# A change to a kernel

A Trainium2 kernel in raw Bass. Each change is traced through the code before it is run; then its result is given, and at the end why.

## The inputs

From the reference program:

~~~python
kernel_name = 'mk_sandwich_d1_jaxref_r8_a56e11'
_drawn_inputs = setup_inputs
def setup_inputs(seed: int=0):
    np.random.seed(seed)
    _w = jnp.asarray
    def _L0_attn_setup():
        import jax, jax.numpy as jnp
        import numpy as np
        DIM = 128
        BATCH = 4
        SEQ = 512
        key = jax.random.key(seed)
        ks = jax.random.split(key, 5)
        s = 1.0 / np.sqrt(DIM)
        x = jax.random.normal(ks[0], (BATCH, SEQ, DIM), dtype=jnp.float32)
        W_in = jax.random.uniform(ks[1], (DIM, DIM), jnp.float32, -s, s)
        b_in = jax.random.uniform(ks[2], (DIM,), jnp.float32, -s, s)
        W_out = jax.random.uniform(ks[3], (DIM, DIM), jnp.float32, -s, s)
        b_out = jax.random.uniform(ks[4], (DIM,), jnp.float32, -s, s)
        decay = jnp.float32(0.25)
        mix = jnp.float32(0.5)
        return {'x': x, 'W_in': W_in, 'b_in': b_in, 'W_out': W_out, 'b_out': b_out, 'decay': decay, 'mix': mix}
    _L0_attn_in = _L0_attn_setup()
    def _L0_ffn_setup():
        import jax, jax.numpy as jnp
        import numpy as np
        E = 8
        TOPK = 2
        D = 128
        F = 512
        B, S = (2, 64)
        def _gmm(x, W, expert_onehot):
            return jnp.einsum('te,td,edf->tf', expert_onehot, x, W)
        key = jax.random.key(seed)
        k1, k2, k3, k4, k5 = jax.random.split(key, 5)
        scale_d = 1.0 / np.sqrt(D)
        scale_f = 1.0 / np.sqrt(F)
        return {'inputs': jax.random.normal(k1, (B, S, D), jnp.float32), 'gate_kernel': jax.random.normal(k2, (D, E), jnp.float32) * scale_d, 'w0': jax.random.normal(k3, (E, D, F), jnp.float32) * scale_d, 'w1': jax.random.normal(k4, (E, D, F), jnp.float32) * scale_d, 'wo': jax.random.normal(k5, (E, F, D), jnp.float32) * scale_f}
    _L0_ffn_in = _L0_ffn_setup()
    _d = {'L0_attn_x': _L0_attn_in['x'], 'L0_attn_W_in': _L0_attn_in['W_in'], 'L0_attn_b_in': _L0_attn_in['b_in'], 'L0_attn_W_out': _L0_attn_in['W_out'], 'L0_attn_b_out': _L0_attn_in['b_out'], 'L0_attn_decay': _L0_attn_in['decay'], 'L0_attn_mix': _L0_attn_in['mix'], 'L0_ffn_gate_kernel': _L0_ffn_in['gate_kernel'], 'L0_ffn_w0': _L0_ffn_in['w0'], 'L0_ffn_w1': _L0_ffn_in['w1'], 'L0_ffn_wo': _L0_ffn_in['wo']}
    _x0 = _d['L0_attn_x']
    _d['L0_attn_x'] = jax.random.normal(jax.random.fold_in(jax.random.key(seed), 1), (8, 512, 128), dtype=_x0.dtype)
    del _x0
    return _d
def setup_inputs(seed=0):
    import zlib
    import numpy as np
    out = dict(_drawn_inputs(seed))
    spreads = {}
    factors = {}
    for name, (base, spread) in spreads.items():
        noise = np.random.default_rng([zlib.crc32(name.encode()), seed]).standard_normal(out[name].shape)
        drawn = base * np.exp(spread * noise) if base else spread * noise
        out[name] = jnp.asarray(drawn.astype(out[name].dtype))
    for name, factor in factors.items():
        out[name] = (out[name] * factor).astype(out[name].dtype)
    return out
~~~

## The kernel

This version passes the check below. Parts that the changes do not touch are left out, as marked.

~~~python
from contextlib import ExitStack
import concourse.bass as bass
from concourse import mybir
F32 = mybir.dt.float32
F32R = mybir.dt.float32r
BF16 = mybir.dt.bfloat16
I32 = mybir.dt.int32
U32 = mybir.dt.uint32
ALU = mybir.AluOpType
ACT = mybir.ActivationFunctionType
AX = mybir.AxisListType
P = 128
B, S, D = 8, 512, 128
E, F, K = 8, 512, 2
T = B * S
G = S // P
FC = F // P
EPS = 1e-5
REGION = T + P
ROW = D + 2
UNROLL = 8
UNROLL_PE = 16
TILES = T * K // P + E - 1
LEAD = -TILES % UNROLL
LEAD_PE = -TILES % UNROLL_PE
SPARE = TILES - T * K // P
NO_PAIR = 2 * K * T
WCOLS = E * F
W_CHUNKS = WCOLS // D
BIAS_ROWS = 96
Y_SLOTS = 4
def sandwich_kernel(nc, x_in, w_in_in, b_in_in, w_out_in, b_out_in, decay_in, mix_in,
                    gate_in, w0_in, w1_in, wo_in, out):
    ctx = ExitStack()
    with ctx:
        def sb(name, shape, dt=F32):
            return ctx.enter_context(nc.sbuf_tensor("sb_" + name, shape, dt))
        def sem(name):
            return ctx.enter_context(nc.semaphore(name))
        def pair(name, shape, dt=F32):
            return [sb(f"{name}{n}", shape, dt) for n in range(2)]
        expert_rows = nc.dram_tensor("expert_rows", [E * REGION + SPARE * P, ROW], F32)
        pair_rows = nc.dram_tensor("pair_rows", [T * K, D], F32)
        x = sb("x", [P, B * G, D])
        w_raw = sb("w_raw", [P, 3 * WCOLS])
# ... lines 46 to 66 left out
        eps = sb("eps", [P, 1])
# ... lines 68 to 71 left out
        token2_i = sb("token2_i", [P, B * G], I32)
# ... lines 73 to 97 left out
        weight = sb("weight", [P, K, B * G])
        denom = sb("denom", [P, B * G])
        weight0_square = sb("weight0_square", [P, B * G])
# ... lines 101 to 113 left out
        y_rows = [early[:, UNROLL * ROW + n * D:UNROLL * ROW + (n + 1) * D]
                  for n in range(Y_SLOTS)]
        x_hi, x_lo = pair("x_hi", [P, P], F32R), pair("x_lo", [P, P], F32R)
        gatedT = pair("gatedT", [P, F])
        silu = [w_raw[:, n * F:(n + 1) * F] for n in (0, 1)]
        gated = [w_raw[:, n * F:(n + 1) * F] for n in (2, 3)]
        y_pair = [sb(f"y_pair{n}", [P, 1], I32) for n in range(Y_SLOTS)]
        pairs_in = w_raw[:, WCOLS:WCOLS + B * G * K * D].rearrange(
            "p (b j k d) -> p b j k d", b=B, j=G, k=K)
        normed4 = [w_raw[:, n * G * D:(n + 1) * G * D].rearrange(
            "p (j d) -> p j d", j=G) for n in (4, 5)]
        scaled_var = pair("scaled_var", [P, G])
        inv4 = pair("inv4_", [P, G])
        stats4, mv4 = pair("stats4_", [P, G, 6]), pair("mv4_", [P, G, 2])
        sd4, rs4, nm4 = pair("sd4_", [P, G]), pair("rs4_", [P, G]), pair("nm4_", [P, G])
        bank = [ctx.enter_context(nc.psum_tensor(f"bank{n}", [P, 512], F32)) for n in range(8)]
        p_xn1T, p_hidden, p_xn2T, p_gate, p_rank = bank[:5]
        p_attn = bank[5:7]
        p_xeT, p_l1, p_l2, p_gatedT = bank[:4]
        p_y = bank[4:6]
        s_x = [sem("x_batch0_in"), sem("x_batch1_in"), sem("x_batch2_in"), sem("x_rest_in")]
        s_small, s_bias_in = sem("small_in"), sem("bias_in")
        s_w_in = [sem("w0_in"), sem("w1_in"), sem("wo_in")]
        s_w_hi = [sem("w0_hi"), sem("w1_hi")]
        s_w_lo = [sem("w0_lo"), sem("w1_lo")]
        s_pool_const, s_pool_step, s_const = sem("pool_const"), sem("pool_step"), sem("const")
        s_wT_ps, s_wT = sem("wT_ps"), sem("wT")
        s_apart = sem("waited_apart")
        names_a = ("stats1 mv1 sd1 rs1 xn1 xn1T_ps shifted mixed hidden_ps hidden states attn_ps "
                   "nm1 nm3 stats2 mv2 sd2 rs2 nm2 normed2 x1 stats3 mv3 sd3 rs3 xn2 "
                   "xn2T_ps xn2T gate_ps gap top8 choice choice_f onehot taken total "
                   "rank_ps rank place4 place")
        a = {n: sem("a_" + n) for n in names_a.split()}
        s_sent = [sem("rows_sent_even"), sem("rows_sent_odd")]
        s_count_ps, s_b, s_table, s_pads = sem("count_ps"), sem("b_step"), sem("table"), sem("pads")
        s_exp = sem("exp")
        names_c = "xeT_ps x_hi x_lo l1_ps l2_ps silu gated gatedT_ps gatedT y_ps y"
        c = {n: sem("c_" + n) for n in names_c.split()}
        s_rows_in = [sem(f"tile_in{n}") for n in range(UNROLL)]
        s_y_sent = [sem(f"y_sent{n}") for n in range(Y_SLOTS)]
        names_d = "weighed m stats mv scaled sd inv rs nm normed out"
        d = {n: sem("d_" + n) for n in names_d.split()}
        s_pairs_in = [sem("pairs_in_even"), sem("pairs_in_odd")]
        s_out = sem("out_written")
        def wait(eng, s, value):
            if not (isinstance(value, int) and value <= 0):
                eng.wait_ge(s, value)
        def wait_apart(eng, s, value):
            eng.wait_ge(s, value).then_inc(s_apart, 1)
        def in_range(n, count):
            return not isinstance(n, int) or 0 <= n < count
        def steps_of(*steps):
            for step, b, n in steps:
                if in_range(b, B):
                    step(b, n)
        def rounds_of_a(eng, a_round):
            for i in (-2, -1, 0, 1):
                a_round(i, i % 2)
            with eng.Fori(2, B - 3, 2) as i:
                for r in (0, 1):
                    a_round(i + r, r)
            for i in range(B - 2, B + 2):
                a_round(i, i % 2)
        def rounds_of_d(eng, a_round):
            for i in (0, 1, 2):
                a_round(i, i % 2)
            with eng.Fori(3, B - 2, 2) as i:
                for r in (0, 1):
                    a_round(i + r, 1 - r)
            for i in (B - 1, B):
                a_round(i, i % 2)
        def rounds_of_tiles(eng, a_round, unroll=UNROLL, lead=LEAD):
            for r in range(unroll - lead):
                a_round(0, r)
            with eng.Fori(unroll, TILES + lead - unroll + 1, unroll) as base:
                for r in range(-lead, unroll - lead):
                    a_round(base, r)
            for r in range(-lead, 3 - lead):
                a_round(TILES + lead, r)
        def chunks_of(n):
            return slice(n * W_CHUNKS, (n + 1) * W_CHUNKS)
        def subtract_hi(eng, n):
            return eng.tensor_tensor(w_parts[:, chunks_of(n), 1, :], w_raw_chunks[:, chunks_of(n)],
                                     w_parts[:, chunks_of(n), 0, :].bitcast(F32), ALU.subtract)
        def x_tile(b):
            return lambda j: x[:, bass.ds(b * G + j, 1), :].rearrange("p o d -> p (o d)")
        def y_of(b, k):
            return pairs_in[:, bass.ds(b, 1), :, k, :].rearrange("p o j d -> p (o j) d")
        def m_tile(b):
            return lambda j: pairs_in[:, bass.ds(b, 1), j, 0, :].rearrange("p o d -> p (o d)")
        def tiles_of(t, b):
            return t[:, bass.ds(b * G, G)]
        def pad_experts(eng, first_expert):
            eng.wait_ge(s_b, 2)
            for e in range(first_expert, E, 2):
                first = eng.value_load(pad_start_i[0:1, e:e + 1], min_val=e * REGION,
                                       max_val=e * REGION + T)
                eng.dma_start(expert_rows[bass.ds(first, P), :], pad_row[:]).then_inc(s_pads, 16)
        block = ctx.enter_context(nc.Block())
        @block.sync
        def _(sp):
            tokens = x_in.rearrange("b (j p) d -> p (b j) d", p=P)
            sp.dma_start(x[:, 0:G], tokens[:, 0:G]).then_inc(s_x[0], 16)
            sp.dma_start(gate[:], gate_in).then_inc(s_small, 16)
            sp.dma_start(b_rows[:], b_out_in.rearrange("(o n) -> o n", o=1).broadcast_to(
                [BIAS_ROWS, D])).then_inc(s_bias_in, 16)
            sp.dma_start(x[:, G:2 * G], tokens[:, G:2 * G]).then_inc(s_x[1], 16)
            sp.wait_ge(s_small, 16 * 6)
            sp.dma_start(x[:, 2 * G:3 * G], tokens[:, 2 * G:3 * G]).then_inc(s_x[2], 16)
            sp.dma_start(x[:, 3 * G:], tokens[:, 3 * G:]).then_inc(s_x[3], 16)
            for n, w in enumerate((w0_in, w1_in)):
                sp.dma_start(w_raw[:, n * WCOLS:(n + 1) * WCOLS].rearrange(
                    "p (e f) -> p e f", e=E), w.rearrange("e d f -> d e f")
                             ).then_inc(s_w_in[n], 16)
            sp.dma_start(w_raw[:, 2 * WCOLS:].rearrange("p (e c n) -> p e c n", e=E, c=FC),
                         wo_in.rearrange("e (c p) n -> p e c n", p=P)).then_inc(s_w_in[2], 16)
            pad_experts(sp, 0)
            sp.wait_ge(s_table, 1)
            def first_row(t):
                return sp.value_load(tile_row_i[0:1, bass.ds(t, 1)], min_val=0,
                                     max_val=E * REGION + (SPARE - 1) * P)
            def load_tile(first, r):
                sp.dma_start(taken_rows[r][:],
                             expert_rows[bass.ds(first, P), :]).then_inc(s_rows_in[r], 16)
            ahead = [first_row(r) for r in range(4)]
            sp.wait_ge(s_pads, 16 * E)
            sp.wait_ge(s_sent[0], 16 * K * G * (B // 2))
            sp.wait_ge(s_sent[1], 16 * K * G * (B // 2) + 16 * SPARE)
            for r in range(UNROLL):
                load_tile(ahead[r] if r < len(ahead) else first_row(r), r)
            for r in range(UNROLL - LEAD):
                sp.wait_ge(c["y"], r + 1)
                load_tile(first_row(UNROLL + r), r)
            with sp.Fori(2 * UNROLL, TILES + LEAD - UNROLL + 1, UNROLL) as base:
                for r in range(-LEAD, UNROLL - LEAD):
                    sp.wait_ge(c["y"], base + (r - UNROLL + 1))
                    load_tile(first_row(base + r), r % UNROLL)
            for n in range(Y_SLOTS):
                sp.wait_ge(s_y_sent[n], 16 * len(range(n, TILES, Y_SLOTS)))
            pairs = pair_rows[:].rearrange("(b j p k) d -> b p j k d", b=B, p=P, k=K)
            def load_pairs(b, par):
                sp.dma_start(pairs_in[:, bass.ds(b, 1)].rearrange("p o j k d -> p (o j k d)"),
                             pairs[bass.ds(b, 1)].rearrange("o p j k d -> (o p) j k d")
                             ).then_inc(s_pairs_in[par], 16)
            for b in (0, 1):
                load_pairs(b, b)
            with sp.Fori(2, B - 1, 2) as b:
                for r in (0, 1):
                    sp.wait_ge(s_pairs_in[r], 8 * b)
                    load_pairs(b + r, r)
            results = out.rearrange("b (j p) d -> b p j d", p=P)
            with sp.Fori(0, B) as b:
                sp.wait_ge(d["out"], b + 1)
                sp.dma_start(results[bass.ds(b, 1)].rearrange("o p j d -> (o p) j d"),
                             tiles_of(x, b)).then_inc(s_out, 16)
            sp.wait_ge(s_out, 16 * B)
        @block.gpsimd
        def _(pool):
            pool.memset(ident[:], 0.0)
            pool.memset(before_b[:], 1.0)
            pool.memset(ones_f[:], 1.0)
            pool.memset(ones_b[:], 1.0)
            pool.memset(pad_row[:], 0.0).then_inc(s_pool_step, 1)
            pool.wait_ge(s_pool_step, 1)
            pool.affine_select(out=ident[:], in_=ident[:], compare_op=ALU.not_equal, fill=1.0,
                               base=0, pattern=[[-1, P]], channel_multiplier=1)
            pool.affine_select(out=before_b[:], in_=before_b[:], compare_op=ALU.is_gt, fill=0.0,
                               base=0, pattern=[[1, P]], channel_multiplier=-1)
            pool.memset(pad_row[:, D:D + 1], float(NO_PAIR))
            pool.iota(expert_i[:], pattern=[[1, E]], base=0, channel_multiplier=0)
            pool.iota(token2_i[:], pattern=[[2 * P, B * G]], base=0, channel_multiplier=2)
            pool.iota(tile_i[:], pattern=[[1, TILES]], base=0,
                      channel_multiplier=0).then_inc(s_pool_const, 1)
            pool.wait_ge(s_pool_const, 1)
            for n in range(SPARE):
                first = E * REGION + n * P
                pool.dma_start(expert_rows[first:first + P, :], pad_row[:]).then_inc(s_sent[1], 16)
            pool.wait_ge(s_w_hi[0], 1)
            subtract_hi(pool, 0).then_inc(s_w_lo[0], 1)
            def a_round(i, par):
                b = i - 2
                if in_range(b, B):
                    wait_apart(pool, a["place"], b + 1)
                    for j in range(G):
                        for k in range(K):
                            pool.indirect_dma_start(
                                expert_rows[:, :],
                                bass.IndirectOffsetOnAxis(ap=place[par][:, k, j:j + 1], axis=0),
                                row[par][:, j, :], None).then_inc(s_sent[par], 16)
            rounds_of_a(pool, a_round)
            def c_round(base, r):
                t = base + (r - 3)
                if in_range(t, TILES):
                    slot = (r - 3) % Y_SLOTS
                    wait_apart(pool, c["y"], t + 1)
                    pool.indirect_dma_start(
                        pair_rows[:, :],
                        bass.IndirectOffsetOnAxis(ap=y_pair[slot][:, 0:1], axis=0),
                        y_rows[slot][:], None, bounds_check=T * K - 1,
                        oob_is_err=False).then_inc(s_y_sent[slot], 16)
            rounds_of_tiles(pool, c_round)
            pool.wait_ge(s_exp, 1)
            def weigh(b, par):
                pool.wait_ge(s_pairs_in[par], 8 * (b - par) + 16)
                rows = y_of(b, 1)
                pool.tensor_tensor(rows, rows, weight[:, 1, bass.ds(b * G, G), None].broadcast_to(
                    [P, G, D]), ALU.mult).then_inc(d["weighed"], 1)
            def add(b, par):
                pool.wait_ge(d["normed"], b + 1)
                pool.tensor_tensor(tiles_of(x, b), tiles_of(x, b), normed4[par],
                                   ALU.add).then_inc(d["out"], 1)
            for b in range(4):
                weigh(b, b % 2)
            with pool.Fori(0, B - 5, 2) as b:
                for r in (0, 1):
                    add(b + r, r)
                    weigh(b + (r + 4), r)
            for b in range(B - 4, B):
                add(b, b % 2)
        @block.scalar
        def _(act):
            for to, of in ((decay, decay_in), (mix, mix_in)):
                act.dma_start(to[:], of.rearrange("(o n) -> o n", o=1).broadcast_to(
                    [P, 1])).then_inc(s_small, 16)
            act.dma_start(w_in[:], w_in_in).then_inc(s_small, 16)
            act.dma_start(w_out[:], w_out_in).then_inc(s_small, 16)
            act.dma_start(b_in[:], b_in_in.rearrange("(p o) -> p o", o=1)).then_inc(s_small, 16)
            act.wait_ge(s_const, 1)
            def root(to, of, name_in, name_out):
                def step(b, n):
                    act.wait_ge(a[name_in], b + 1)
                    act.activation(to[n][:], of[n][:, :, 1], ACT.Sqrt,
                                   bias=eps[:]).then_inc(a[name_out], 1)
                return step
            def normalise(to, of, rs, nm, s_done):
                for j in range(G):
                    last = act.activation(to(j), of(j), ACT.Identity, scale=rs[:, j:j + 1],
                                          bias=nm[:, j:j + 1])
                last.then_inc(s_done, 1)
            root1, root2, root3 = (root(*of) for of in (
                (sd1, mv1, "mv1", "sd1"), (sd2, mv2, "mv2", "sd2"), (sd3, mv3, "mv3", "sd3")))
            def normalise1(b, n):
                act.wait_ge(a["nm1"], b + 1)
                normalise(lambda j: xn1[:, j, :], x_tile(b), rs1[n], nm1[n], a["xn1"])
            def shift(b, n):
                if isinstance(b, int) and b == 0:
                    act.wait_ge(s_const, 2)
                act.wait_ge(a["xn1T_ps"], b + 1)
                act.activation(shifted[:, 1:S], p_xn1T[:, 0:S - 1], ACT.Copy,
                               scale=one_minus_mix[:]).then_inc(a["shifted"], 1)
            def relu(b, n):
                act.wait_ge(a["hidden_ps"], b + 1)
                act.activation(hidden, p_hidden[:], ACT.Relu,
                               bias=b_in[:]).then_inc(a["hidden"], 1)
            def normalise2(b, n):
                act.wait_ge(a["nm2"], b + 1)
                normalise(lambda j: normed2[:, j, :], lambda j: p_attn[n][:, j * D:(j + 1) * D],
                          rs2[n], nm2[n], a["normed2"])
            def normalise3(b, n):
                if n:
                    wait(act, s_sent[1], 8 * K * G * (b - 1) + 16 * SPARE)
                else:
                    wait(act, s_sent[0], 8 * K * G * b)
                act.wait_ge(a["nm3"], b + 1)
                normalise(lambda j: row[n][:, j, 0:D], x_tile(b), rs3[n], nm3[n], a["xn2"])
            def turned(b, n):
                act.wait_ge(a["xn2T_ps"], b + 1)
                act.activation(xn2T[:], p_xn2T[:], ACT.Copy).then_inc(a["xn2T"], 1)
            def a_round(i, par):
                now, one, two, nxt = i, i - 1, i - 2, i + 1
                odd = 1 - par
                steps_of((turned, two, par), (root2, one, odd), (normalise2, one, odd),
                         (normalise1, nxt, odd), (relu, now, par), (root1, i + 2, par),
                         (root3, one, odd), (shift, nxt, odd), (normalise3, one, odd))
# ... lines 388 to 402 left out
                                   ACT.Silu).then_inc(c["silu"], 1)
                t = base + (r - 2)
                if in_range(t, TILES):
                    act.wait_ge(c["gatedT_ps"], t + 1)
                    act.activation(gatedT[r % 2][:], p_gatedT[:],
                                   ACT.Copy).then_inc(c["gatedT"], 1)
            rounds_of_tiles(act, c_round)
            act.wait_ge(a["gap"], B)
            act.activation(weight[:, 1, :], logit_gap[:], ACT.Exp).then_inc(s_exp, 1)
            def d_round(i, par):
                if in_range(i, B):
                    act.wait_ge(d["scaled"], i + 1)
                    act.activation(sd4[par][:], scaled_var[par][:], ACT.Sqrt,
                                   bias=eps[:]).then_inc(d["sd"], 1)
                b = i - 1
                if in_range(b, B):
                    wait(act, d["out"], b - 1)
                    act.wait_ge(d["nm"], b + 1)
                    normalise(lambda j: normed4[1 - par][:, j, :],
                              m_tile(b), rs4[1 - par], nm4[1 - par], d["normed"])
            rounds_of_d(act, d_round)
        @block.vector
        def _(dve):
            dve.memset(eps[:], EPS)
            dve.memset(shifted[:, 0:1], 0.0)
            dve.memset(b_parts[:], 0.0)
            dve.memset(taken[0][:, G, :], 0.0).then_inc(s_const, 1)
            def constants():
                dve.wait_ge(s_pool_const, 1)
                dve.tensor_copy(expert_f[:], expert_i[:])
# ... lines 433 to 436 left out
                dve.tensor_scalar(one_minus_mix[:], mix[:], -1.0, 1.0, ALU.mult,
                                  ALU.add).then_inc(s_const, 1)
                dve.tensor_scalar(decay_row[:].rearrange("p (j n) -> p j n", j=G),
                                  ones_f[:, None, :].broadcast_to([P, G, P]), decay[:], None,
# ... lines 441 to 444 left out
            def split_bias():
# ... lines 446 to 458 left out
                for n in range(3):
                    last = dve.tensor_copy(b_parts[32 * n:32 * n + 1, :],
                                           b_part[n][32 * n:32 * n + 1, :])
                last.then_inc(s_const, 1)
            def stats(to, rows, s_stats):
                for j in range(G):
                    last = dve.bn_stats(to[:, j, :], rows(j))
                last.then_inc(s_stats, 1)
            def mean_var(mv, of, b, s_stats, s_mv):
                wait_apart(dve, s_stats, b + 1)
                for j in range(G):
                    last = dve.bn_aggr(mv[:, j, :], of[:, j, :])
                last.then_inc(s_mv, 1)
            def minus_mean_over_sd(nm, mv, rs, b, s_rs, s_nm):
                dve.wait_ge(s_rs, b + 1)
                dve.scalar_tensor_tensor(out=nm[:], in0=mv[:, :, 0], scalar=-1.0, in1=rs[:],
                                         op0=ALU.mult, op1=ALU.mult).then_inc(s_nm, 1)
            norms = {1: (stats1, mv1, sd1, rs1, nm1), 2: (stats2, mv2, sd2, rs2, nm2),
                     3: (stats3, mv3, sd3, rs3, nm3)}
            def mv_step(k):
                def step(b, n):
                    mean_var(norms[k][1][n], norms[k][0][n], b, a[f"stats{k}"], a[f"mv{k}"])
                return step
            def rs_step(k):
                def step(b, n):
                    dve.wait_ge(a[f"sd{k}"], b + 1)
                    dve.reciprocal(norms[k][3][n][:], norms[k][2][n][:]).then_inc(a[f"rs{k}"], 1)
                return step
            def nm_step(k):
                def step(b, n):
                    minus_mean_over_sd(norms[k][4][n], norms[k][1][n], norms[k][3][n], b,
                                       a[f"rs{k}"], a[f"nm{k}"])
                return step
# ... lines 492 to 494 left out
            def sums1(b, n):
                if isinstance(b, int) and b < len(s_x):
                    dve.wait_ge(s_x[b], 16)
                stats(stats1[n], x_tile(b), a["stats1"])
            def sums2(b, n):
                wait_apart(dve, a["attn_ps"], b + 1)
                stats(stats2[n], lambda j: p_attn[n][:, j * D:(j + 1) * D], a["stats2"])
            def sums3(b, n):
                wait_apart(dve, a["x1"], b + 1)
                stats(stats3[n], x_tile(b), a["stats3"])
            def mix_rows(b, n):
                dve.wait_ge(a["shifted"], b + 1)
                dve.scalar_tensor_tensor(out=mixed, in0=p_xn1T[:], scalar=mix[:], in1=shifted,
                                         op0=ALU.mult, op1=ALU.add).then_inc(a["mixed"], 1)
            def scan(b, n):
                if isinstance(b, int) and b == 0:
                    split_bias()
                dve.wait_ge(a["hidden"], b + 1)
                dve.tensor_tensor_scan(states[:], decay_row[:], hidden, 0.0, ALU.mult,
                                       ALU.add).then_inc(a["states"], 1)
            def residual(b, n):
                dve.wait_ge(a["normed2"], b + 1)
                dve.tensor_tensor(tiles_of(x, b), tiles_of(x, b), normed2[:],
                                  ALU.add).then_inc(a["x1"], 1)
            logits = p_gate[:, 0:G * E].rearrange("p (j e) -> p j e", j=G)
            def top(b, n):
                wait_apart(dve, a["gate_ps"], b + 1)
                for j in range(G):
                    last = dve.max(top8[n][:, j, :], logits[:, j, :])
                last.then_inc(a["top8"], 1)
            def top_experts(b, n):
                wait_apart(dve, a["top8"], b + 1)
                for j in range(G):
                    last = dve.max_index(choice8[n][:, j, :], top8[n][:, j, :], logits[:, j, :])
                last.then_inc(a["choice"], 1)
                dve.tensor_tensor(logit_gap[:, bass.ds(b * G, G)], top8[n][:, :, 1],
                                  top8[n][:, :, 0], ALU.subtract).then_inc(a["gap"], 1)
            def choices(b, n):
                dve.wait_ge(a["choice"], b + 1)
                dve.tensor_copy(choice_f[n][:], choice8[n][:, :, 0:K].rearrange(
                    "p j k -> p k j")).then_inc(a["choice_f"], 1)
            def one_hot(b, n):
                dve.wait_ge(a["choice_f"], b + 1)
                dve.tensor_tensor(
                    onehot[n][:].rearrange("p k j e -> p (k j) e"),
                    expert_f[:, None, :].broadcast_to([P, K * G, E]),
                    choice_f[n][:].rearrange("p k j -> p (k j)")[:, :, None].broadcast_to(
                        [P, K * G, E]), ALU.is_equal).then_inc(a["onehot"], 1)
                dve.tensor_copy(row[n][:, :, D + 1], choice_f[n][:, 0, :])
                dve.tensor_copy(row[n][:, :, D], token2_f[:, bass.ds(b * G, G)])
            def taken_by(b, n):
                dve.wait_ge(a["onehot"], b + 1)
                dve.tensor_tensor(taken[n][:, 0:G, :], onehot[n][:, 0], onehot[n][:, 1],
                                  ALU.add).then_inc(a["taken"], 1)
            def taken_so_far(b, n):
                dve.wait_ge(a["taken"], b + 1)
                with nc.allow_low_precision("whole numbers up to 32"):
                    dve.tensor_reduce(taken[1 - n][:, G, :],
                                      taken[n][:].rearrange("p j e -> p e j"), axis=AX.X,
                                      op=ALU.add).then_inc(a["total"], 1)
            def rank(b, n):
                dve.wait_ge(a["rank_ps"], b + 1)
                dve.tensor_tensor(rank_f[n][:],
                                  p_rank[:, 0:G * E].rearrange("p (j e) -> p j e", j=G),
                                  region_f[:, None, :].broadcast_to([P, G, E]),
                                  ALU.add).then_inc(a["rank"], 1)
            def chosen_rank(b, n):
                dve.wait_ge(a["rank"], b + 1)
                for k in range(K):
                    last = dve.tensor_tensor(place4[n][:, k], onehot[n][:, k], rank_f[n][:],
                                             ALU.mult)
                last.then_inc(a["place4"], 1)
            def places(b, n):
                dve.wait_ge(a["place4"], b + 1)
                with nc.allow_low_precision("whole numbers below 2 ** 24"):
                    dve.tensor_reduce(place[n][:], place4[n][:], axis=AX.X,
                                      op=ALU.add).then_inc(a["place"], 1)
            def a_round(i, par):
                now, one, two, nx2 = i, i - 1, i - 2, i + 2
                odd = 1 - par
                steps_of((mix_rows, now, par), (sums2, one, odd), (means2, one, odd),
                         (inverse2, one, odd), (offset2, one, odd), (sums1, nx2, par),
                         (top, two, par), (means1, nx2, par), (top_experts, two, par),
                         (choices, two, par), (residual, one, odd), (one_hot, two, par),
                         (taken_by, two, par), (sums3, one, odd), (taken_so_far, two, par),
                         (scan, now, par), (inverse1, nx2, par), (means3, one, odd),
                         (rank, two, par), (inverse3, one, odd), (offset1, nx2, par))
                if isinstance(i, int) and i == -2:
                    constants()
                steps_of((offset3, one, odd), (chosen_rank, two, par), (places, two, par))
                if isinstance(i, int) and i == 1:
                    dve.wait_ge(s_w_in[0], 16)
                    dve.tensor_copy(w_parts[:, chunks_of(0), 0, :],
                                    w_raw_chunks[:, chunks_of(0)]).then_inc(s_w_hi[0], 1)
            rounds_of_a(dve, a_round)
            steps = [0]
            def step(ins):
                steps[0] += 1
                ins.then_inc(s_b, 1)
                dve.wait_ge(s_b, steps[0])
# ... lines 595 to 611 left out
            dve.scalar_tensor_tensor(out=tile_row_i[:], in0=tile_f[:], scalar=float(P),
                                     in1=tile_row[:], op0=ALU.mult,
                                     op1=ALU.add).then_inc(s_table, 1)
            dve.wait_ge(s_w_hi[1], 1)
            subtract_hi(dve, 1).then_inc(s_w_lo[1], 1)
            def c_round(base, r):
# ... lines 618 to 623 left out
                if in_range(t, TILES):
                    dve.wait_ge(c["silu"], t + 1)
                    dve.wait_ge(c["l2_ps"], t + 1)
                    dve.tensor_tensor(gated[(r - 1) % 2][:], p_l2[:], silu[(r - 1) % 2][:],
                                      ALU.mult).then_inc(c["gated"], 1)
                t = base + (r - 3)
                if in_range(t, TILES):
                    slot = (r - 3) % Y_SLOTS
                    dve.wait_ge(c["y_ps"], t + 1)
                    wait(dve, s_y_sent[slot],
                         (16 // Y_SLOTS) * base + 16 * ((r - 3) // Y_SLOTS))
                    source = taken_rows[(r - 3) % UNROLL]
                    dve.scalar_tensor_tensor(
                        out=y_pair[slot][:], in0=source[:, D + 1:D + 2],
                        scalar=tile_expert[:, bass.ds(t, 1)], in1=source[:, D:D + 1],
                        op0=ALU.not_equal, op1=ALU.add)
                    dve.tensor_copy(y_rows[slot][:], p_y[(r - 3) % 2][:, 0:D]
                                    ).then_inc(c["y"], 1)
            rounds_of_tiles(dve, c_round)
            dve.wait_ge(s_exp, 1)
            step(dve.tensor_scalar(denom[:], weight[:, 1, :], 1.0, None, ALU.add))
            step(dve.reciprocal(weight[:, 0, :], denom[:]))
            step(dve.tensor_tensor(weight0_square[:], weight[:, 0, :], weight[:, 0, :], ALU.mult))
            def d_round(i, par):
                one, p1 = i - 1, 1 - par
                if in_range(i, B):
                    dve.wait_ge(d["weighed"], i + 1)
                    dve.tensor_tensor(y_of(i, 0), y_of(i, 0), y_of(i, 1),
                                      ALU.add).then_inc(d["m"], 1)
                if in_range(one, B):
                    dve.wait_ge(d["sd"], one + 1)
                    dve.reciprocal(inv4[p1][:], sd4[p1][:]).then_inc(d["inv"], 1)
                if in_range(i, B):
                    wait_apart(dve, d["m"], i + 1)
                    stats(stats4[par], m_tile(i), d["stats"])
                if in_range(one, B):
                    dve.wait_ge(d["inv"], one + 1)
                    dve.tensor_tensor(rs4[p1][:], inv4[p1][:], weight[:, 0, bass.ds(one * G, G)],
                                      ALU.mult).then_inc(d["rs"], 1)
                if in_range(i, B):
                    mean_var(mv4[par], stats4[par], i, d["stats"], d["mv"])
                if in_range(one, B):
                    minus_mean_over_sd(nm4[p1], mv4[p1], rs4[p1], one, d["rs"], d["nm"])
                if in_range(i, B):
                    dve.wait_ge(d["mv"], i + 1)
                    dve.tensor_tensor(scaled_var[par][:], mv4[par][:, :, 1],
                                      weight0_square[:, bass.ds(i * G, G)],
                                      ALU.mult).then_inc(d["scaled"], 1)
            rounds_of_d(dve, d_round)
        @block.tensor
        def _(pe):
            pe.wait_ge(s_pool_const, 1)
            pe.wait_ge(s_small, 16 * 6)
            pe.transpose(p_hidden[:, 0:D], w_in[:], ident[:])
            pe.transpose(p_hidden[:, D:2 * D], w_out[:], ident[:]).then_inc(s_wT_ps, 1)
            def turn1(b, n):
                pe.wait_ge(a["xn1"], b + 1)
                for j in range(G):
                    last = pe.transpose(p_xn1T[:, j * P:(j + 1) * P], xn1[:, j, :], ident[:])
                last.then_inc(a["xn1T_ps"], 1)
            def times_w_in(b, n):
                if isinstance(b, int) and b == 0:
                    pe.wait_ge(s_wT, 1)
                pe.wait_ge(a["mixed"], b + 1)
                pe.matmul(p_hidden[:], w_inT[:], mixed, start=True,
                          stop=True).then_inc(a["hidden_ps"], 1)
            def times_w_out(b, n):
                if isinstance(b, int) and b == 0:
                    pe.wait_ge(s_const, 8)
                pe.wait_ge(a["states"], b + 1)
                pe.matmul(p_attn[n][:], ones_b[0:BIAS_ROWS, :],
                          b_parts[:, None, :].broadcast_to([BIAS_ROWS, G, D]), start=True,
                          stop=False)
                for j in range(G):
                    last = pe.matmul(p_attn[n][:, j * D:(j + 1) * D],
                                     states[:, j * P:(j + 1) * P], w_outT[:], start=False,
                                     stop=(j == G - 1))
                last.then_inc(a["attn_ps"], 1)
            def turn2(b, n):
                pe.wait_ge(a["xn2"], b + 1)
                for j in range(G):
                    last = pe.transpose(p_xn2T[:, j * P:(j + 1) * P], row[n][:, j, 0:D], ident[:])
                last.then_inc(a["xn2T_ps"], 1)
            def times_gate(b, n):
                pe.wait_ge(a["xn2T"], b + 1)
                for j in range(G):
                    last = pe.matmul(p_gate[:, j * E:(j + 1) * E], xn2T[:, j * P:(j + 1) * P],
                                     gate[:], start=True, stop=True)
                last.then_inc(a["gate_ps"], 1)
            def ranks(b, n):
                pe.wait_ge(a["total"], b + 1)
                pe.matmul(p_rank[:, 0:G * E], before_b[:],
                          taken[n][:, 0:G, :].rearrange("p j e -> p (j e)"), start=True,
                          stop=False)
                for j in range(G - 1):
                    pe.matmul(p_rank[:, (j + 1) * E:G * E], ones_b[:],
                              taken[n][:, j:j + 1, :].broadcast_to([P, G - 1 - j, E]),
                              start=False, stop=False)
                pe.matmul(p_rank[:, 0:G * E], ones_b[:],
                          taken[n][:, G:G + 1, :].broadcast_to([P, G, E]), start=False,
                          stop=True).then_inc(a["rank_ps"], 1)
            def a_round(i, par):
                now, two, nxt = i, i - 2, i + 1
                steps_of((turn2, two, par), (times_gate, two, par), (times_w_in, now, par),
                         (ranks, two, par), (turn1, nxt, 1 - par), (times_w_out, now, par))
# ... lines 729 to 733 left out
            def chunk_of(t):
                return pe.value_load(tile_chunk_i[0:1, bass.ds(t, 1)], min_val=0,
                                     max_val=(E - 1) * FC)
            def layer(to, x_hi, x_lo, first_chunk):
                w_hi, w_lo = (w_parts[:, bass.ds(first_chunk, FC), part, :] for part in (0, 1))
                pe.matmul(to, x_hi, w_hi, start=True, stop=False)
                pe.matmul(to, x_lo, w_hi, start=False, stop=False)
                return pe.matmul(to, x_hi, w_lo, start=False, stop=True)
            chunks = {}
            def c_round(base, r):
                first = 0 if isinstance(base, int) and base == 0 else -LEAD_PE
                t = base + r
                if in_range(t, TILES + 1):
                    wait(pe, c["x_lo"], t)
                if in_range(t, TILES):
                    pe.wait_ge(s_rows_in[r % UNROLL],
# ... lines 750 to 753 left out
                if in_range(t, TILES):
# ... lines 755 to 759 left out
                    n = (r - 1) % 2
                    wait(pe, c["silu"], t)
                    layer(p_l1[:], x_hi[n][:], x_lo[n][:], chunks[r]).then_inc(c["l1_ps"], 1)
                    wait(pe, c["gated"], t)
# ... lines 764 to 792 left out
_INS = ["L0_attn_x", "L0_attn_W_in", "L0_attn_b_in", "L0_attn_W_out", "L0_attn_b_out",
        "L0_attn_decay", "L0_attn_mix", "L0_ffn_gate_kernel", "L0_ffn_w0", "L0_ffn_w1",
        "L0_ffn_wo"]
def kernel(**inputs):
# ... lines 797 to 802 left out
    for name in _INS:
        array = np.ascontiguousarray(inputs[name]).reshape(np.shape(inputs[name]) or (1,))
        arrays["in_" + name] = array
        args.append(nc.dram_tensor("in_" + name, array.shape, _mybir.dt.from_np(array.dtype),
                                   kind="ExternalInput").ap())
    out = nc.dram_tensor("out_dram", (B, S, D), F32, kind="ExternalOutput").ap()
# ... lines 809 to 812 left out
~~~

## The check

Each version is built for the chip and then run in the instruction-level simulator with its race detector on. The run must end, and the outputs must be finite and agree with the reference within bounds. A version can fail by a data race, a semaphore race, a deadlock, NaN or inf, wrong values, a read of memory that it has not written, or a refusal by the build. The simulator fills memory that was never written with NaN and refuses most reads of bytes that still belong to an earlier tile.

## Change 1, to the kernel above

~~~diff
--- before.py
+++ after.py
@@ -29,6 +29,7 @@
 W_CHUNKS = WCOLS // D
 BIAS_ROWS = 96
 Y_SLOTS = 4
+GROUPS = ((0, 1), (1, 3), (3, 5), (5, 7), (7, 8))
 def sandwich_kernel(nc, x_in, w_in_in, b_in_in, w_out_in, b_out_in, decay_in, mix_in,
                     gate_in, w0_in, w1_in, wo_in, out):
     ctx = ExitStack()
@@ -120,12 +121,12 @@
         y_pair = [sb(f"y_pair{n}", [P, 1], I32) for n in range(Y_SLOTS)]
         pairs_in = w_raw[:, WCOLS:WCOLS + B * G * K * D].rearrange(
             "p (b j k d) -> p b j k d", b=B, j=G, k=K)
-        normed4 = [w_raw[:, n * G * D:(n + 1) * G * D].rearrange(
-            "p (j d) -> p j d", j=G) for n in (4, 5)]
-        scaled_var = pair("scaled_var", [P, G])
-        inv4 = pair("inv4_", [P, G])
-        stats4, mv4 = pair("stats4_", [P, G, 6]), pair("mv4_", [P, G, 2])
-        sd4, rs4, nm4 = pair("sd4_", [P, G]), pair("rs4_", [P, G]), pair("nm4_", [P, G])
+        normed4 = w_raw[:, 0:B * G * D].rearrange(
+            "p (n d) -> p n d", d=D)
+        stats4 = sb("stats4", [P, B * G, 6])
+        mv4 = sb("mv4", [P, B * G, 2])
+        scaled_var, sd4, inv4, rs4, nm4 = (sb(n, [P, B * G]) for n in (
+            "scaled_var", "sd4", "inv4", "rs4", "nm4"))
         bank = [ctx.enter_context(nc.psum_tensor(f"bank{n}", [P, 512], F32)) for n in range(8)]
         p_xn1T, p_hidden, p_xn2T, p_gate, p_rank = bank[:5]
         p_attn = bank[5:7]
@@ -151,9 +152,9 @@
         c = {n: sem("c_" + n) for n in names_c.split()}
         s_rows_in = [sem(f"tile_in{n}") for n in range(UNROLL)]
         s_y_sent = [sem(f"y_sent{n}") for n in range(Y_SLOTS)]
-        names_d = "weighed m stats mv scaled sd inv rs nm normed out"
+        names_d = "m stats mv scaled sd inv rs nm normed out"
         d = {n: sem("d_" + n) for n in names_d.split()}
-        s_pairs_in = [sem("pairs_in_even"), sem("pairs_in_odd")]
+        s_pairs_in = [sem(f"pairs_in{n}") for n in range(len(GROUPS))]
         s_out = sem("out_written")
         def wait(eng, s, value):
             if not (isinstance(value, int) and value <= 0):
@@ -174,14 +175,6 @@
                     a_round(i + r, r)
             for i in range(B - 2, B + 2):
                 a_round(i, i % 2)
-        def rounds_of_d(eng, a_round):
-            for i in (0, 1, 2):
-                a_round(i, i % 2)
-            with eng.Fori(3, B - 2, 2) as i:
-                for r in (0, 1):
-                    a_round(i + r, 1 - r)
-            for i in (B - 1, B):
-                a_round(i, i % 2)
         def rounds_of_tiles(eng, a_round, unroll=UNROLL, lead=LEAD):
             for r in range(unroll - lead):
                 a_round(0, r)
@@ -197,10 +190,8 @@
                                      w_parts[:, chunks_of(n), 0, :].bitcast(F32), ALU.subtract)
         def x_tile(b):
             return lambda j: x[:, bass.ds(b * G + j, 1), :].rearrange("p o d -> p (o d)")
-        def y_of(b, k):
-            return pairs_in[:, bass.ds(b, 1), :, k, :].rearrange("p o j d -> p (o j) d")
-        def m_tile(b):
-            return lambda j: pairs_in[:, bass.ds(b, 1), j, 0, :].rearrange("p o d -> p (o d)")
+        def sums(n):
+            return pairs_in[:, n // G, n % G, 0, :]
         def tiles_of(t, b):
             return t[:, bass.ds(b * G, G)]
         def pad_experts(eng, first_expert):
@@ -250,23 +241,17 @@
                     load_tile(first_row(base + r), r % UNROLL)
             for n in range(Y_SLOTS):
                 sp.wait_ge(s_y_sent[n], 16 * len(range(n, TILES, Y_SLOTS)))
-            pairs = pair_rows[:].rearrange("(b j p k) d -> b p j k d", b=B, p=P, k=K)
-            def load_pairs(b, par):
-                sp.dma_start(pairs_in[:, bass.ds(b, 1)].rearrange("p o j k d -> p (o j k d)"),
-                             pairs[bass.ds(b, 1)].rearrange("o p j k d -> (o p) j k d")
-                             ).then_inc(s_pairs_in[par], 16)
-            for b in (0, 1):
-                load_pairs(b, b)
-            with sp.Fori(2, B - 1, 2) as b:
-                for r in (0, 1):
-                    sp.wait_ge(s_pairs_in[r], 8 * b)
-                    load_pairs(b + r, r)
-            results = out.rearrange("b (j p) d -> b p j d", p=P)
-            with sp.Fori(0, B) as b:
-                sp.wait_ge(d["out"], b + 1)
-                sp.dma_start(results[bass.ds(b, 1)].rearrange("o p j d -> (o p) j d"),
-                             tiles_of(x, b)).then_inc(s_out, 16)
-            sp.wait_ge(s_out, 16 * B)
+            pairs = pair_rows[:].rearrange("(b p n) d -> p b (n d)", b=B, p=P)
+            for g, (first, end) in enumerate(GROUPS):
+                sp.dma_start(pairs_in[:, first:end].rearrange("p b j k d -> p b (j k d)"),
+                             pairs[:, first:end]).then_inc(s_pairs_in[g], 16)
+            results = out.rearrange("b (j p) d -> p b j d", p=P)
+            for g, (first, end) in enumerate(GROUPS):
+                sp.wait_ge(d["out"], g + 1)
+                sp.dma_start(results[:, first:end],
+                             x[:, first * G:end * G].rearrange("p (b j) d -> p b j d", j=G)
+                             ).then_inc(s_out, 16)
+            sp.wait_ge(s_out, 16 * len(GROUPS))
         @block.gpsimd
         def _(pool):
             pool.memset(ident[:], 0.0)
@@ -281,7 +266,8 @@
                                base=0, pattern=[[1, P]], channel_multiplier=-1)
             pool.memset(pad_row[:, D:D + 1], float(NO_PAIR))
             pool.iota(expert_i[:], pattern=[[1, E]], base=0, channel_multiplier=0)
-            pool.iota(token2_i[:], pattern=[[2 * P, B * G]], base=0, channel_multiplier=2)
+            pool.iota(token2_i[:].rearrange("p (b j) -> p b j", b=B),
+                      pattern=[[K * S, B], [K, G]], base=0, channel_multiplier=K * G)
             pool.iota(tile_i[:], pattern=[[1, TILES]], base=0,
                       channel_multiplier=0).then_inc(s_pool_const, 1)
             pool.wait_ge(s_pool_const, 1)
@@ -312,24 +298,10 @@
                         y_rows[slot][:], None, bounds_check=T * K - 1,
                         oob_is_err=False).then_inc(s_y_sent[slot], 16)
             rounds_of_tiles(pool, c_round)
-            pool.wait_ge(s_exp, 1)
-            def weigh(b, par):
-                pool.wait_ge(s_pairs_in[par], 8 * (b - par) + 16)
-                rows = y_of(b, 1)
-                pool.tensor_tensor(rows, rows, weight[:, 1, bass.ds(b * G, G), None].broadcast_to(
-                    [P, G, D]), ALU.mult).then_inc(d["weighed"], 1)
-            def add(b, par):
-                pool.wait_ge(d["normed"], b + 1)
-                pool.tensor_tensor(tiles_of(x, b), tiles_of(x, b), normed4[par],
-                                   ALU.add).then_inc(d["out"], 1)
-            for b in range(4):
-                weigh(b, b % 2)
-            with pool.Fori(0, B - 5, 2) as b:
-                for r in (0, 1):
-                    add(b + r, r)
-                    weigh(b + (r + 4), r)
-            for b in range(B - 4, B):
-                add(b, b % 2)
+            for g, (first, end) in enumerate(GROUPS[:-1]):
+                pool.wait_ge(d["normed"], g + 1)
+                pool.tensor_tensor(x[:, first * G:end * G], x[:, first * G:end * G],
+                                   normed4[:, first * G:end * G], ALU.add).then_inc(d["out"], 1)
         @block.scalar
         def _(act):
             for to, of in ((decay, decay_in), (mix, mix_in)):
@@ -409,18 +381,21 @@
             rounds_of_tiles(act, c_round)
             act.wait_ge(a["gap"], B)
             act.activation(weight[:, 1, :], logit_gap[:], ACT.Exp).then_inc(s_exp, 1)
-            def d_round(i, par):
-                if in_range(i, B):
-                    act.wait_ge(d["scaled"], i + 1)
-                    act.activation(sd4[par][:], scaled_var[par][:], ACT.Sqrt,
-                                   bias=eps[:]).then_inc(d["sd"], 1)
-                b = i - 1
-                if in_range(b, B):
-                    wait(act, d["out"], b - 1)
-                    act.wait_ge(d["nm"], b + 1)
-                    normalise(lambda j: normed4[1 - par][:, j, :],
-                              m_tile(b), rs4[1 - par], nm4[1 - par], d["normed"])
-            rounds_of_d(act, d_round)
+            def root4(g, first, end):
+                act.wait_ge(d["scaled"], g + 1)
+                act.activation(sd4[:, first * G:end * G], scaled_var[:, first * G:end * G],
+                               ACT.Sqrt, bias=eps[:]).then_inc(d["sd"], 1)
+            def normalise4(g, first, end):
+                act.wait_ge(d["nm"], g + 1)
+                for n in range(first * G, end * G):
+                    last = act.activation(normed4[:, n, :], sums(n), ACT.Identity,
+                                          scale=rs4[:, n:n + 1], bias=nm4[:, n:n + 1])
+                last.then_inc(d["normed"], 1)
+            for g, (first, end) in enumerate(GROUPS):
+                root4(g, first, end)
+                if g:
+                    normalise4(g - 1, *GROUPS[g - 1])
+            normalise4(len(GROUPS) - 1, *GROUPS[-1])
         @block.vector
         def _(dve):
             dve.memset(eps[:], EPS)
@@ -644,32 +619,62 @@
             step(dve.tensor_scalar(denom[:], weight[:, 1, :], 1.0, None, ALU.add))
             step(dve.reciprocal(weight[:, 0, :], denom[:]))
             step(dve.tensor_tensor(weight0_square[:], weight[:, 0, :], weight[:, 0, :], ALU.mult))
-            def d_round(i, par):
-                one, p1 = i - 1, 1 - par
-                if in_range(i, B):
-                    dve.wait_ge(d["weighed"], i + 1)
-                    dve.tensor_tensor(y_of(i, 0), y_of(i, 0), y_of(i, 1),
-                                      ALU.add).then_inc(d["m"], 1)
-                if in_range(one, B):
-                    dve.wait_ge(d["sd"], one + 1)
-                    dve.reciprocal(inv4[p1][:], sd4[p1][:]).then_inc(d["inv"], 1)
-                if in_range(i, B):
-                    wait_apart(dve, d["m"], i + 1)
-                    stats(stats4[par], m_tile(i), d["stats"])
-                if in_range(one, B):
-                    dve.wait_ge(d["inv"], one + 1)
-                    dve.tensor_tensor(rs4[p1][:], inv4[p1][:], weight[:, 0, bass.ds(one * G, G)],
-                                      ALU.mult).then_inc(d["rs"], 1)
-                if in_range(i, B):
-                    mean_var(mv4[par], stats4[par], i, d["stats"], d["mv"])
-                if in_range(one, B):
-                    minus_mean_over_sd(nm4[p1], mv4[p1], rs4[p1], one, d["rs"], d["nm"])
-                if in_range(i, B):
-                    dve.wait_ge(d["mv"], i + 1)
-                    dve.tensor_tensor(scaled_var[par][:], mv4[par][:, :, 1],
-                                      weight0_square[:, bass.ds(i * G, G)],
-                                      ALU.mult).then_inc(d["scaled"], 1)
-            rounds_of_d(dve, d_round)
+            def sum_pairs(g, first, end):
+                dve.wait_ge(s_pairs_in[g], 16)
+                for n in range(first * G, end * G):
+                    last = dve.scalar_tensor_tensor(
+                        out=sums(n), in0=pairs_in[:, n // G, n % G, 1, :],
+                        scalar=weight[:, 1, n:n + 1], in1=sums(n), op0=ALU.mult, op1=ALU.add)
+                last.then_inc(d["m"], 1)
+            def stats_of(g, first, end):
+                dve.wait_ge(d["m"], g + 1)
+                for n in range(first * G, end * G):
+                    last = dve.bn_stats(stats4[:, n, :], sums(n))
+                last.then_inc(d["stats"], 1)
+            def aggregate(g, first, end):
+                dve.wait_ge(d["stats"], g + 1)
+                for n in range(first * G, end * G):
+                    last = dve.bn_aggr(mv4[:, n, :], stats4[:, n, :])
+                last.then_inc(d["mv"], 1)
+            def scaled(g, first, end):
+                dve.wait_ge(d["mv"], g + 1)
+                dve.tensor_tensor(scaled_var[:, first * G:end * G], mv4[:, first * G:end * G, 1],
+                                  weight0_square[:, first * G:end * G],
+                                  ALU.mult).then_inc(d["scaled"], 1)
+            def inverse(g, first, end):
+                dve.wait_ge(d["sd"], g + 1)
+                dve.reciprocal(inv4[:, first * G:end * G],
+                               sd4[:, first * G:end * G]).then_inc(d["inv"], 1)
+            def scale(g, first, end):
+                dve.wait_ge(d["inv"], g + 1)
+                dve.tensor_tensor(rs4[:, first * G:end * G], inv4[:, first * G:end * G],
+                                  weight[:, 0, first * G:end * G], ALU.mult).then_inc(d["rs"], 1)
+            def offset(g, first, end):
+                dve.wait_ge(d["rs"], g + 1)
+                dve.scalar_tensor_tensor(out=nm4[:, first * G:end * G],
+                                         in0=mv4[:, first * G:end * G, 0], scalar=-1.0,
+                                         in1=rs4[:, first * G:end * G], op0=ALU.mult,
+                                         op1=ALU.mult).then_inc(d["nm"], 1)
+            for g in range(len(GROUPS) + 1):
+                now, before = (g, *GROUPS[g % len(GROUPS)]), (g - 1, *GROUPS[g - 1])
+                if g < len(GROUPS):
+                    sum_pairs(*now)
+                if g:
+                    inverse(*before)
+                if g < len(GROUPS):
+                    stats_of(*now)
+                if g:
+                    scale(*before)
+                if g < len(GROUPS):
+                    aggregate(*now)
+                if g:
+                    offset(*before)
+                if g < len(GROUPS):
+                    scaled(*now)
+            first, end = GROUPS[-1]
+            dve.wait_ge(d["normed"], len(GROUPS))
+            dve.tensor_tensor(x[:, first * G:end * G], x[:, first * G:end * G],
+                              normed4[:, first * G:end * G], ALU.add).then_inc(d["out"], 1)
         @block.tensor
         def _(pe):
             pe.wait_ge(s_pool_const, 1)
~~~

### Trace

**Step 1. Inventory of the diff.**
- `GROUPS = ((0,1),(1,3),(3,5),(5,7),(7,8))`: new batch grouping.
- `normed4` becomes `w_raw[:, 0:B*G*D]`. `stats4`, `mv4`, `scaled_var`, `sd4`, `inv4`, `rs4`, `nm4` become single full-size tensors.
- `names_d` loses `weighed`; `s_pairs_in` becomes five semaphores.
- `rounds_of_d`, `y_of`, `m_tile` are removed; `sums(n)` is added.
- SP: pair loads and result stores go per group; `d["out"]` is waited at `g + 1`.
- Pool: new iota pattern for `token2_i`; `weigh` removed; adds only for `GROUPS[:-1]`.
- Scalar: `root4`, `normalise4` per group.
- Vector: new phase-d steps, plus the final add for `GROUPS[-1]`, which increments `d["out"]`.

**Step 2. Does the new token numbering match the new load?** The iota gives 1024·b + 2·j + 8·p, at most 7168 + 6 + 1016 = 8190. With k added this is at most 8191 = `T * K - 1`, so the bounds check keeps every real pair. The load views `pair_rows` as `(b p n) d` with n = 8, so row 1024·b + 8·p + n holds n = 2·j + k. The destination flattens `(j k d)`, the same order. For b=3, p=5, j=2, k=1 both sides give 3072 + 40 + 5 = 3117. `NO_PAIR` = 16384 stays outside. The map is one-to-one over all 8192 rows, so every pair row is written before the load.

**Step 3. Are the pair loads ordered and shaped?** SP waits for every `s_y_sent[n]` before the first load. Group 1 moves [128, 2, 1024] on both sides. Each load has its own semaphore, waited at 16 once, so two loads in flight cannot mix counts. `pairs_in` spans columns 4096 to 12288, exactly the end of `w_raw`, as before.

**Step 4. Does `normed4` now hit live bytes?** It covers columns 0 to 4095. `silu` and `gated` occupy 0 to 2047, which the old `normed4` (2048 to 3071) avoided. The first write is `normalise4(0)`, behind `d["nm"] >= 1`. DVE reaches that increment only after `s_pairs_in[0]`. That load follows all `s_y_sent`, hence `c["y"]` for every tile. The DVE readers of `silu` increment `c["gated"]`. The PE readers of `gated` lead to `c["gatedT_ps"]`, on which ACT itself waits up to `t + 1` for each tile. The w0 raw halves in columns 2048 to 4095 were read by the hi copy and by Pool's `subtract_hi`. `s_w_lo[0]` is posted on Pool before its later `s_y_sent` DMAs, which gate SP. Those bytes are free by then.

**Step 5. DVE dependencies in phase d.** With g=0: `sum_pairs` waits on the load, and `weight` was completed by `step(...)`, which waits for each result. `stats_of` waits `m >= 1`, `aggregate` waits `stats >= 1`, `scaled` waits `mv >= 1`. With g=1: `inverse(0)` waits `sd >= 1`, `scale` waits `inv`, `offset` waits `rs`. `mv4` for group 0 was already waited on by `scaled(0)`. At g=5 only the `before` parts run, with `GROUPS[4]`. At g=0, `GROUPS[-1]` is formed and unused. In-place `sums(n)` reads and writes the same elements. `rs4` multiplies by weight 0 and the variance by its square, so (m − mean)·w0/sqrt(w0²·var + eps) is the earlier formula.

**Step 6. Can ACT and DVE wait on each other?** ACT runs root4(0), root4(1), normalise4(0), root4(2), and so on. `scaled(1)` comes after `offset(0)` on DVE, which needs only sd 1 from root4(0). In the middle, root4(3) needs `scaled(3)`, behind inverse(2), needing root4(2), already issued. At the end, inverse(4) needs root4(4), which precedes normalise4(3). There is no cycle. The final DVE add waits `normed >= 5`, supplied by ACT after `nm >= 5`, which DVE posted earlier.

**Step 7. Removed waits.** ACT's `wait(act, d["out"], b - 1)` guarded reuse of two `normed4` slots; each group now has its own columns, so none is reused. Pool's `s_exp` wait went with `weigh`; Pool no longer reads `weight`. The `s_pairs_in` reuse waits are covered by separate semaphores.

**Step 8. Who may satisfy SP's wait on `d["out"]`?** Pool executes for g = 0..3 `pool.wait_ge(d["normed"], g + 1)` and an add that increments `d["out"]`. DVE executes `dve.wait_ge(d["normed"], len(GROUPS))` and its add, also incrementing `d["out"]`. SP waits `d["out"] >= g + 1` before storing group g. For g=3 the intended four increments are Pool's. Is Pool's fourth increment ordered before DVE's? DVE depends on ACT's fifth `normed`; ACT's normalise4(4) waits only on `d["nm"]`. No ACT or DVE wait names `d["out"]` any more, and nothing else Pool posts reaches them in this phase. So the two increments are unordered.

Counting a possible schedule: Pool has finished groups 0 to 2 (`d["out"]` = 3) and is still adding group 3, [128, 1024] elements. ACT finishes group 4 (four 128-column activations), and DVE adds [128, 512]. DVE posts the fourth increment, SP passes `>= 4` and stores `x[:, 20:28]` while Pool is still writing it. The Trainium skill states that the engines are independent and ordered only through semaphores, so no engine order closes this. The waits for 1, 2 and 3 have the same gap in principle. Only `>= 5` is safe, needing all five.

**Step 9. Is mixed incrementing itself sound elsewhere?** `s_small` and `s_out` also have several in-flight contributors, but their waits ask for the complete totals, 16·6 and 16·5. The new `d["out"]` waits are partial counts with two engines contributing, a different case.

**Step 10. Stores, legality, space.** Result group 1 is [128, 2, 4, 128] on both sides, with d contiguous. Pool's operands are all SBUF. `x[:, 28:32]` on DVE is disjoint from Pool's up to 28, so the writes themselves do not collide. Small tensors grow from 416 to 1664 bytes per partition; the total cannot be formed because declarations are left out, and the growth is small. Three more pair semaphores minus `weighed` adds two. The omitted parts of `constants` and `c_round` do not touch `d["out"]` in any printed line.

**Step 11. Weighing.** Numbering, aliasing, arithmetic and progress close. The open fault is the `d["out"]` count: Pool's and DVE's unordered increments can each meet a partial SP wait. A data race on `x` for group 3 is its consequence on some schedules, while the ambiguous semaphore wait exists in the ordering itself. The forecast is a semaphore race first reported on `d["out"]`.

Verdict before the run: it fails with a semaphore race (chance of passing: 7 in 100).

### Result

The version failed with a semaphore race.

~~~text
SemaphoreRace: DVE (I-2397) increments semaphore 198:d_out from 4 to 5 and is not ordered after SP (I-537)'s wait for it >= 1, which can be met by Pool (I-814) (incremented it to 1) and also by this update: on hardware the wait may pass after either.
~~~

## Trying a fix

Step 8 found it: DVE's increment from 4 to 5 is the last group's add. The message names SP's wait for >= 1, met by Pool's I-814, the first of the gapped waits. A repair must keep DVE's count out of Pool's partial waits; a separate semaphore does that.

~~~diff
--- before.py
+++ after.py
@@ -153,5 +153,5 @@
         s_rows_in = [sem(f"tile_in{n}") for n in range(UNROLL)]
         s_y_sent = [sem(f"y_sent{n}") for n in range(Y_SLOTS)]
-        names_d = "m stats mv scaled sd inv rs nm normed out"
+        names_d = "m stats mv scaled sd inv rs nm normed out out_last"
         d = {n: sem("d_" + n) for n in names_d.split()}
         s_pairs_in = [sem(f"pairs_in{n}") for n in range(len(GROUPS))]
@@ -248,5 +248,8 @@
             results = out.rearrange("b (j p) d -> p b j d", p=P)
             for g, (first, end) in enumerate(GROUPS):
-                sp.wait_ge(d["out"], g + 1)
+                if g < len(GROUPS) - 1:
+                    sp.wait_ge(d["out"], g + 1)
+                else:
+                    sp.wait_ge(d["out_last"], 1)
                 sp.dma_start(results[:, first:end],
                              x[:, first * G:end * G].rearrange("p (b j) d -> p b j d", j=G)
@@ -675,5 +678,5 @@
             dve.wait_ge(d["normed"], len(GROUPS))
             dve.tensor_tensor(x[:, first * G:end * G], x[:, first * G:end * G],
-                              normed4[:, first * G:end * G], ALU.add).then_inc(d["out"], 1)
+                              normed4[:, first * G:end * G], ALU.add).then_inc(d["out_last"], 1)
         @block.tensor
         def _(pe):
~~~

Pool alone now raises d["out"], in its own order, from 1 to 4, and SP's first four waits match those counts. The fifth store waits for DVE's single increment of d["out_last"]. One more semaphore is allocated; the message numbers d_out 198 and the core has 256, so room is likely. No new cycle arises, since DVE's add waits only on ACT. A second race hidden behind the first is the remaining risk. Chance of passing: 91 in 100.

The patched version passed the check.

The run confirms that the patched version passes in the simulator; it was not run on a chip. The patch cures the fault: Pool alone raises `d["out"]`, and the fifth store waits for DVE's own add. It costs one more semaphore, and neither the grouping nor the overlap of the two adds is given up. The three hunks were tested only together, and no other printed place needs mending.

## Why change 1 failed

An increment that a wait for at least a count did not count is safe if it is ordered after the wait, or after the increments that the wait counted. DVE's add is ordered after neither: it waits only for ACT's `d["normed"]`, and ACT's `normalise4` only for `d["nm"]`. Before the change every increment of `d["out"]` was Pool's, in Pool's own order.

A chip could be harmed (not run): the Trainium skill's architecture overview says that engines run in parallel and synchronise only through semaphores, so DVE's increment could stand in for Pool's pending one.

The trace in hindsight. The forecast of the trace was right, and step 8 decided it. Its worked schedule used the wait for 4, while the message names the wait for 1, which the step covered with "The waits for 1, 2 and 3 have the same gap in principle". The recounts hold: 416 and 1664 bytes, 8190, 3117, columns 20 to 28. Step 5 credits `step(...)` with completing `weight` before `sum_pairs`, but the part read there, `weight[:, 1, n:n + 1]`, is written by ACT's Exp, and DVE's `dve.wait_ge(s_exp, 1)` orders that read. Step 4's closing of the w0 halves ("Those bytes are free by then") likely rests partly on left-out lines, since no printed wait on `s_w_lo[0]` shows the subtraction complete. The patched version keeps the renumbering, the `normed4` placement and the phase-d steps, so in the simulator that doubt did not turn into a failure.

To carry over. When part of the work moves to another engine but keeps its increment on a shared semaphore, list every incrementer and test each partial wait with the new engine's increment arriving first. A partial wait races where an increment that it does not count could stand in for one that it counts and is ordered after neither the wait nor the increments that it counts; a wait for the full total counts them all.
